# Conditioned relative-position attention, gated recurrence and top-one expert feed-forward

A Trainium2 kernel in raw Bass, and a series of changes to it. Each change is traced through the code, then its result is given.

The kernel first loads and transposes inputs and weights, then forms the conditioned activation `yT` and the query, key and value tensors. Attention runs in `GROUPS` = 16 groups of eight head pairs: `pe` fills PSUM banks, the scalar engine takes exponentials, the vector engine adds position terms and normalizes, and relative positions are skewed through the DRAM tensor `skew`. A recurrence of 256 steps follows, unrolled by eight, where `bank[0]` to `bank[2]` hold the gate sums for 128 steps at a time and the `st` tensors keep two slots each. The last phase handles eight tiles of 128 tokens, choosing one expert per token and storing `y_out`. Every ordering between engines is an explicit counting semaphore.

## The inputs

The reference program's inputs, by name, type and shape:

~~~text
x: float32 [4, 256, 128]
fside_Bx1x1024x16_0: float32 [4, 1, 128, 16]
cond_1024: float32 [4, 128]
L0_cond_W: float32 [128, 128]
L0_cond_fc_bias: float32 [128]
L0_attn_Wq: float32 [128, 1024]
L0_attn_Wkv: float32 [128, 2048]
L0_attn_Wo: float32 [1024, 128]
L0_attn_bo: float32 [128]
L0_attn_rel_emb: float32 [129, 64]
L0_cond2_W_z: float32 [128, 128]
L0_cond2_U_z: float32 [128, 128]
L0_cond2_C_z: float32 [128, 128]
L0_cond2_b_z: float32 [128]
L0_cond2_W_r: float32 [128, 128]
L0_cond2_U_r: float32 [128, 128]
L0_cond2_C_r: float32 [128, 128]
L0_cond2_b_r: float32 [128]
L0_cond2_W: float32 [128, 128]
L0_cond2_U: float32 [128, 128]
L0_cond2_C: float32 [128, 128]
L0_cond2_b: float32 [128]
L0_ffn_gate_w: float32 [8, 128]
L0_ffn_w_gate: float32 [8, 64, 128]
L0_ffn_w_up: float32 [8, 64, 128]
L0_ffn_w_down: float32 [8, 128, 64]
~~~

## The kernel

This version passes the check below.

~~~python
from contextlib import ExitStack
import concourse.bass as bass
from concourse import mybir
F32 = mybir.dt.float32
F16 = mybir.dt.float16
BF16 = mybir.dt.bfloat16
U32 = mybir.dt.uint32
ALU = mybir.AluOpType
ACT = mybir.ActivationFunctionType
AX_X = mybir.AxisListType.X
B, T, D = 4, 256, 128
RANK = 16
HEADS, DH = 16, 64
PAIRS = HEADS // 2
INNER = HEADS * DH
POS = 64
CH = 64
NCH = T // CH
GROUPS = NCH * B
RW = 2 * T - 1
EW = T + CH - 1
SCALE = DH ** -0.5
EXPERTS, HID = 8, 64
LOWEST = 3.0e38
SPLIT = 4096.0
UNROLL = 8
TOK = 128
STEPS_TILE = TOK // B
def build(nc, x, side, cond, w_cond, fc_bias, wq, wkv, wo, bo, rel,
          w_z, u_z, c_z, b_z, w_r, u_r, c_r, b_r, w_c, u_c, c_c, b_c,
          gate_w, w_gate, w_up, w_down, out):
    with ExitStack() as ctx:
        def sb(name, shape, dt=F32):
            return ctx.enter_context(nc.sbuf_tensor(name, shape, dt))
        def sem(name):
            return ctx.enter_context(nc.semaphore(name))
        bank = [ctx.enter_context(nc.psum_tensor(f"bank{i}", [128, 512], F32)) for i in range(8)]
        skew = nc.dram_tensor("skew", (PAIRS, 128, EW), F32, kind="Internal").ap()
        ident = sb("ident", [128, 128])
        flip = sb("flip", [128, 128])
        ones4 = sb("ones4", [128, 4])
        x_nat = sb("x_nat", [128, B * T // 128, D])
        f_nat = sb("f_nat", [128, B, RANK])
        cond_nat = sb("cond_nat", [B, D])
        w_nat = sb("w_nat", [128, D])
        rel_nat = sb("rel_nat", [128, 2, DH])
        rel_end = sb("rel_end", [128, 2])
        cols = sb("cols", [128, 5])
        wq_sb = sb("wq_sb", [128, INNER])
        wkv_sb = sb("wkv_sb", [128, 2 * INNER])
        wo_sb = sb("wo_sb", [128, PAIRS, D])
        wx = sb("wx", [128, 3, D])
        wu = sb("wu", [128, 3, D])
        wc = sb("wc", [128, 3, D])
        gate_nat = sb("gate_nat", [EXPERTS, D])
        ffn_nat = sb("ffn_nat", [128, 3, 512])
        xT = sb("xT", [128, B * T])
        wT = sb("wT", [128, D])
        condT = sb("condT", [128, B])
        ybias = sb("ybias", [128, B])
        fT = sb("fT", [RANK, B, 128])
        mix = sb("mix", [128, B, D])
        yT = sb("yT", [128, B * T])
        kT = sb("kT", [128, B, PAIRS, T])
        qT = sb("qT", [128, NCH, B, PAIRS, CH])
        v_sb = sb("v_sb", [128, B, PAIRS, 2, 128])
        rext = sb("rext", [128, RW + 1])
        vbias = sb("vbias", [128, 3, B])
        ffnT = sb("ffnT", [128, 3, 512])
        gateT = sb("gateT", [128, EXPERTS])
        qa = sb("qa", [128, 2, 128])
        qb = sb("qb", [128, 2, 128])
        e_sb = sb("e_sb", [128, 4, EW])
        pos = sb("pos", [128, PAIRS, T])
        s_sb = sb("s_sb", [128, 2, T])
        p_sb = sb("p_sb", [128, 2, T])
        pt_sb = sb("pt_sb", [128, 2, T])
        nmax = sb("nmax", [128, PAIRS])
        rsum = sb("rsum", [128, PAIRS])
        rinv = sb("rinv", [128, PAIRS])
        o_sb = sb("o_sb", [128, PAIRS, DH])
        oT = sb("oT", [128, PAIRS, CH])
        x1T = sb("x1T", [128, T, B])
        up32 = sb("up32", [128, D])
        parts = sb("parts", [128, 3, 3, D], BF16)
        uw = sb("uw", [128, 3, 2, 2, 3, D], BF16)
        st = {n: sb(n, [128, 2, B], dt) for n, dt in (
            ("tr", F32), ("tz", F32), ("hh", F32), ("d", F32), ("d8", F32), ("q1", F16), ("q8", F32), ("q2", F16),
            ("b1", F16), ("b8", F32), ("b2", F16), ("z8", F32), ("g1", F16), ("g8", F32), ("g2", F16))}
        hist = x_nat[:, :, :].rearrange("p a d -> p (a d)").rearrange("p (t b) -> p t b", b=B)
        hs = sb("hs", [128, B, STEPS_TILE])
        xs = sb("xs", [128, B, STEPS_TILE])
        lg = sb("lg", [128, EXPERTS])
        top = sb("top", [128, 8])
        idx = sb("idx", [128, 8], U32)
        idxf = sb("idxf", [128, 1])
        rw = sb("rw", [128, 1])
        rw2 = sb("rw2", [128, 1])
        pad = sb("pad", [128, 4])
        iota = sb("iota", [128, EXPERTS])
        mask = sb("mask", [128, EXPERTS])
        gm = sb("gm", [128, EXPERTS, HID])
        um = sb("um", [128, EXPERTS, HID])
        th = sb("th", [128, EXPERTS, HID])
        sg, act_h = th, um
        aT = sb("aT", [128, 4, 128])
        y_out = sb("y_out", [128, D])
        ld = {n: sem(f"ld_{n}") for n in ("x", "cond", "rel", "w", "att", "gru", "ffn")}
        consts = sem("consts")
        setup_pe = sem("setup_pe")
        setup_act = sem("setup_act")
        setup_dve = sem("setup_dve")
        dve_self = sem("dve_self")
        kqv_pe, kqv_act, kqv_dve = sem("kqv_pe"), sem("kqv_act"), sem("kqv_dve")
        qa_ready, qb_ready = sem("qa_ready"), sem("qb_ready")
        qr_done, e_ready = sem("qr_done"), sem("e_ready")
        e_stored = [sem(f"e_stored{u}") for u in range(PAIRS)]
        pos_in = [sem(f"pos_in{u}") for u in range(PAIRS)]
        qk_done, s_ready, p_ready = sem("qk_done"), sem("s_ready"), sem("p_ready")
        t_done, pt_ready, pv_done, o_ready = sem("t_done"), sem("pt_ready"), sem("pv_done"), sem("o_ready")
        rinv_ready = sem("rinv_ready")
        ot_done, oT_ready, wo_done, x1_ready = sem("ot_done"), sem("oT_ready"), sem("wo_done"), sem("x1_ready")
        u_self = sem("u_self")
        gru_init = sem("gru_init")
        xp_done = sem("xp_done")
        r_pre, z_pre, c_pre = sem("r_pre"), sem("z_pre"), sem("c_pre")
        tr_ok, tz_ok, hh_ok = sem("tr_ok"), sem("tz_ok"), sem("hh_ok")
        q1_ok, q8_ok, q2_ok = sem("q1_ok"), sem("q8_ok"), sem("q2_ok")
        b1_ok, b8_ok, b2_ok, z8_ok = sem("b1_ok"), sem("b8_ok"), sem("b2_ok"), sem("z8_ok")
        g1_ok, g8_ok, g2_ok, d8_ok, d_ok = sem("g1_ok"), sem("g8_ok"), sem("g2_ok"), sem("d8_ok"), sem("d_ok")
        hist_ok = sem("hist_ok")
        hs_ok, lg_done, gu_done, th_ok = sem("hs_ok"), sem("lg_done"), sem("gu_done"), sem("th_ok")
        rwt_ok, fdve, at_done, aT_ok, y_done, y_ok = (sem("rwt_ok"), sem("fdve"), sem("at_done"), sem("aT_ok"),
                                                      sem("y_done"), sem("y_ok"))
        act_free = sem("act_free")
        stored = sem("stored")
        block = ctx.enter_context(nc.Block())
        col = lambda v: v.rearrange("(p a) -> p a", a=1)
        def kqv_out(item, src, copy):
            kind, a, s = item
            if kind == "k":
                return copy(kT[:, 2 * s:2 * s + 2, a, :], src[:, :].rearrange("p (b n) -> p b n", b=2))
            if kind == "q":
                return copy(qT[:, :, 2 * s:2 * s + 2, a, :], src[:, :].rearrange("p (b c n) -> p c b n", b=2, c=NCH))
            return copy(v_sb[:, a // 2, 4 * s:4 * s + 4, a % 2, :], src[:, :].rearrange("p (h d) -> p h d", h=4))
        @block.sync
        def _(sp):
            sp.dma_start(x_nat[:, :, :], x.rearrange("b (a p) d -> p (b a) d", p=128)).then_inc(ld["x"], 16)
            sp.dma_start(f_nat[:, :, :], side.rearrange("b a p r -> p (b a) r")).then_inc(ld["cond"], 16)
            sp.dma_start(cond_nat[:, :], cond).then_inc(ld["cond"], 16)
            sp.dma_start(w_nat[:, :], w_cond).then_inc(ld["cond"], 16)
            for k, vec in enumerate((fc_bias, bo, b_r, b_z, b_c)):
                sp.dma_start(cols[:, k:k + 1], col(vec)).then_inc(ld["cond"], 16)
            for e in range(2):
                sp.dma_start(rel_nat[:, e, :], rel[0:128, :]).then_inc(ld["rel"], 16)
                sp.dma_start(rel_end[e * DH:(e + 1) * DH, 0:1], rel[2 * POS:2 * POS + 1, :].rearrange("a d -> d a")).then_inc(ld["rel"], 16)
                sp.dma_start(rel_end[e * DH:(e + 1) * DH, 1:2], rel[0:1, :].rearrange("a d -> d a")).then_inc(ld["rel"], 16)
            def skew_unit(g, u):
                sp.wait_ge(e_ready, g * PAIRS + u + 1)
                sp.dma_start(skew[u], e_sb[:, u % 4, :]).then_inc(e_stored[u], 16)
            def unskew_unit(g, u):
                sp.wait_ge(e_stored[u], g * 16 + 16)
                for e in range(2):
                    src = skew[u, e * CH:(e + 1) * CH, :].copy()
                    src = bass.AP(tensor=src.tensor, offset=src.offset + CH - 1, ap=[[EW - 1, CH], [1, T]])
                    sp.dma_start(pos[e * CH:(e + 1) * CH, u, :], src).then_inc(pos_in[u], 16)
            def skew_group(g):
                for u in range(PAIRS + 1):
                    if u < PAIRS:
                        skew_unit(g, u)
                    if u:
                        unskew_unit(g, u - 1)
            skew_group(0)
            with sp.Fori(0, GROUPS - 1) as i:
                skew_group(i + 1)
            with sp.Fori(0, B * T // TOK) as i:
                row = sp.snap(i * STEPS_TILE)
                sp.wait_ge(y_ok, i + 1)
                for b in range(B):
                    sp.dma_start(out[b, bass.ds(row, STEPS_TILE), :],
                                 y_out[b * STEPS_TILE:(b + 1) * STEPS_TILE, :]).then_inc(stored, 16)
            sp.wait_ge(stored, 16 * B * B * T // TOK)
        @block.gpsimd
        def _(pool):
            pool.memset(ident[:, :], 0.0).then_inc(consts, 1)
            pool.memset(flip[:, :], 0.0).then_inc(consts, 1)
            pool.memset(qa[:, :, :], 0.0).then_inc(consts, 1)
            pool.memset(qb[:, :, :], 0.0).then_inc(consts, 1)
            for e in range(EXPERTS):
                pool.memset(iota[:, e:e + 1], float(e))
            pool.memset(rext[:, :], 0.0).then_inc(consts, 1)
            pool.wait_ge(consts, 5)
            pool.affine_select(out=ident[:, :], in_=ident[:, :], compare_op=ALU.not_equal, fill=1.0,
                               base=0, pattern=[[-1, 128]], channel_multiplier=1).then_inc(consts, 1)
            pool.affine_select(out=flip[:, :], in_=flip[:, :], compare_op=ALU.not_equal, fill=1.0,
                               base=-127, pattern=[[1, 128]], channel_multiplier=1).then_inc(consts, 1)
            def stage(dst, ready, used, g, u, first):
                n = g * PAIRS + u
                if not (first and u < 2):
                    pool.wait_ge(used, n - 1)
                for e in range(2):
                    h = slice(e * DH, (e + 1) * DH)
                    ins = pool.tensor_copy(dst[h, u % 2, e * CH:(e + 1) * CH], qT2[h, bass.ds(n * CH, CH)])
                ins.then_inc(ready, 1)
            qT2 = qT[:, :, :, :, :].rearrange("p c b h n -> p (c b h n)")
            pool.wait_ge(kqv_act, KQV_ACT)
            pool.wait_ge(kqv_dve, KQV_DVE)
            for u in range(PAIRS):
                stage(qa, qa_ready, qr_done, 0, u, True)
            def both(i, u):
                stage(qa, qa_ready, qr_done, i + 1, u, False)
            for u in range(PAIRS):
                both(0, u)
                stage(qb, qb_ready, qk_done, 0, u, True)
            with pool.Fori(1, GROUPS - 1) as i:
                for u in range(PAIRS):
                    both(i, u)
                    stage(qb, qb_ready, qk_done, i, u, False)
            for u in range(PAIRS):
                stage(qb, qb_ready, qk_done, GROUPS - 1, u, False)
            with pool.Fori(0, T // UNROLL) as i:
                for k in range(UNROLL):
                    pool.wait_ge(d_ok, i * UNROLL + k + 2)
                    pool.tensor_copy(hist[:, bass.ds(i * UNROLL + k, 1), :], st["d"][:, k % 2:k % 2 + 1, :]).then_inc(hist_ok, 1)
        @block.tensor
        def _(pe):
            mm = pe.matmul
            pe.wait_ge(consts, 7)
            pe.wait_ge(ld["x"], 16)
            for s in range(2):
                for k in range(4):
                    ins = pe.transpose(bank[s][:, k * 128:(k + 1) * 128], x_nat[:, s * 4 + k, :], ident[:, :])
                ins.then_inc(setup_pe, 1)
            pe.wait_ge(ld["cond"], 128)
            pe.transpose(bank[2][:, 0:128], w_nat[:, :], ident[:, :])
            pe.transpose(bank[2][:, 128:128 + B], cond_nat[:, :], ident[0:B, 0:B]).then_inc(setup_pe, 1)
            for b in range(B):
                ins = pe.transpose(bank[3][0:RANK, b * 128:(b + 1) * 128], f_nat[:, b, :], ident[:, :])
            ins.then_inc(setup_pe, 1)
            pe.wait_ge(ld["rel"], 96)
            pe.transpose(bank[4][:, 0:128], rel_nat[:, :, :].rearrange("p a d -> p (a d)"), flip[:, :]).then_inc(setup_pe, 1)
            pe.wait_ge(setup_act, 2)
            for b in range(B):
                ins = mm(bank[5][:, b * 128:(b + 1) * 128], fT[:, b, :], fT[:, b, :], start=True, stop=True)
            ins.then_inc(setup_pe, 1)
            pe.wait_ge(setup_dve, 5)
            pe.wait_ge(setup_act, 3)
            for b in range(B):
                mm(bank[7 - b][:, 0:T], mix[:, b, :], xT[:, b * T:(b + 1) * T],
                   start=True, stop=True).then_inc(setup_pe, 1)
            pe.wait_ge(ld["ffn"], 64)
            for j in range(3):
                for k in range(4):
                    ins = pe.transpose(bank[j][:, k * 128:(k + 1) * 128], ffn_nat[:, j, k * 128:(k + 1) * 128], ident[:, :])
                ins.then_inc(setup_pe, 1)
            pe.wait_ge(ld["gru"], 144)
            pe.transpose(bank[3][:, 0:EXPERTS], gate_nat[:, :], ident[0:EXPERTS, 0:EXPERTS])
            for k in range(3):
                ins = mm(bank[3][:, 16 + 4 * k:20 + 4 * k], wc[:, k, :], condT[:, :], start=True, stop=True)
            ins.then_inc(setup_pe, 1)
            pe.wait_ge(ld["att"], 48)
            pe.wait_ge(setup_act, 7)
            pe.wait_ge(setup_dve, SETUP_DVE)
            pe.wait_ge(setup_act, SETUP_ACT)
            for n, (kind, a, s) in enumerate(KQV):
                if n >= 8:
                    pe.wait_ge(*((kqv_act, n // 2 - 3) if n % 2 == 0 else (kqv_dve, (n - 1) // 2 - 3)))
                half = slice(s * 512, (s + 1) * 512)
                if kind == "k":
                    ins = mm(bank[n % 8][:, :], wkv_sb[:, a * 128:(a + 1) * 128], yT[:, half], start=True, stop=True)
                elif kind == "q":
                    ins = mm(bank[n % 8][:, :], wq_sb[:, a * 128:(a + 1) * 128], yT[:, half], start=True, stop=True)
                else:
                    ins = mm(bank[n % 8][:, :], yT[:, a * 128:(a + 1) * 128], wkv_sb[:, INNER + s * 512:INNER + (s + 1) * 512],
                             start=True, stop=True)
                ins.then_inc(kqv_pe, 1)
            kT2 = kT[:, :, :, :].rearrange("p b h n -> p (b h n)")
            v2 = v_sb[:, :, :, :, :].rearrange("p b h r d -> p (b h r d)")
            def positions(g, u, first):
                n = g * PAIRS + u
                pe.wait_ge(qa_ready, n + 1)
                if not (first and u < 2):
                    pe.wait_ge(e_ready, n - 1)
                mm(bank[u % 2][:, 0:EW], qa[:, u % 2, :], rext[:, bass.ds(T - CH - (g // B) * CH, EW)],
                   start=True, stop=True).then_inc(qr_done, 1)
            def scores(g, u, first):
                n = g * PAIRS + u
                pe.wait_ge(qb_ready, n + 1)
                if not (first and u < 2):
                    pe.wait_ge(s_ready, n - 1)
                mm(bank[2 + u % 2][:, 0:T], qb[:, u % 2, :], kT2[:, bass.ds(((g % B) * PAIRS + u) * T, T)],
                   start=True, stop=True).then_inc(qk_done, 1)
            def transpose_p(g, u, first):
                n = g * PAIRS + u
                pe.wait_ge(p_ready, n + 1)
                if not (first and u < 2):
                    pe.wait_ge(o_ready, n - 1)
                for r in range(2):
                    ins = pe.transpose(bank[4 + u % 2][:, r * 128:(r + 1) * 128], p_sb[:, u % 2, r * 128:(r + 1) * 128], ident[:, :])
                ins.then_inc(t_done, 1)
            def values(g, u):
                n = g * PAIRS + u
                pe.wait_ge(pt_ready, n + 1)
                for r in range(2):
                    ins = mm(bank[4 + u % 2][:, T:T + 128], pt_sb[:, u % 2, r * 128:(r + 1) * 128],
                             v2[:, bass.ds((((g % B) * PAIRS + u) * 2 + r) * 128, 128)], start=(r == 0), stop=(r == 1))
                ins.then_inc(pv_done, 1)
            def project(g):
                pe.wait_ge(o_ready, g * PAIRS + PAIRS)
                for u in range(0, PAIRS, 2):
                    ins = pe.transpose(bank[6][:, u * 64:u * 64 + 128], o_sb[:, u:u + 2, :].rearrange("p u d -> p (u d)"), ident[:, :])
                ins.then_inc(ot_done, 1)
                pe.wait_ge(oT_ready, g * 4 + 4)
                for u in range(PAIRS):
                    ins = mm(bank[7][:, 0:CH], wo_sb[:, u, :], oT[:, u, :], start=(u == 0), stop=(u == PAIRS - 1))
                ins.then_inc(wo_done, 1)
            def group(g, ahead, first):
                for u in range(PAIRS + 2):
                    if u < PAIRS:
                        if ahead:
                            positions(g + 1, u, False)
                        scores(g, u, first)
                    if 1 <= u <= PAIRS:
                        transpose_p(g, u - 1, first)
                    if u >= 2:
                        values(g, u - 2)
                if not first:
                    pe.wait_ge(x1_ready, g)
                project(g)
            pe.wait_ge(kqv_act, KQV_ACT)
            pe.wait_ge(kqv_dve, KQV_DVE)
            for u in range(PAIRS):
                positions(0, u, True)
            group(0, True, True)
            with pe.Fori(1, GROUPS - 1) as i:
                group(i, True, False)
            group(GROUPS - 1, False, False)
            x1f = x1T[:, :, :].rearrange("p t b -> p (t b)")
            pe.wait_ge(x1_ready, GROUPS)
            pe.wait_ge(gru_init, 6)
            with pe.Fori(0, 2) as c:
                pe.wait_ge(hh_ok, c * 128)
                for k in range(3):
                    mm(bank[k][:, :], wx[:, k, :], x1f[:, bass.ds(c * 512, 512)], start=True, stop=True)
                    mm(bank[k][:, :], ident[:, :], vbias[:, k:k + 1, :].broadcast_to([128, 128, B]), start=False, stop=True,
                       skip_group_check=True)
                with pe.Fori(0, 128 // UNROLL) as i:
                    for k in range(UNROLL):
                        t = c * 128 + i * UNROLL + k
                        w = bass.ds((i * UNROLL + k) * B, B)
                        now, before = k % 2, 1 - k % 2
                        def product(gate, use, low, operand):
                            for j in range(3):
                                last = mm(bank[gate][:, w], uw[:, gate, use, low, j, :], operand, start=False, stop=True,
                                          skip_group_check=True)
                            return last
                        if True:
                            pe.wait_ge(b1_ok, t + 1)
                            product(0, 1, 0, st["b1"][:, before, :])
                            product(1, 1, 0, st["b1"][:, before, :])
                            pe.wait_ge(b2_ok, t + 1)
                            product(0, 1, 1, st["b2"][:, before, :])
                            product(1, 1, 1, st["b2"][:, before, :])
                        pe.wait_ge(g1_ok, t + 1)
                        product(0, 0, 0, st["g1"][:, before, :])
                        product(1, 0, 0, st["g1"][:, before, :])
                        pe.wait_ge(g2_ok, t + 1)
                        product(0, 0, 1, st["g2"][:, before, :]).then_inc(r_pre, 1)
                        product(1, 0, 1, st["g2"][:, before, :]).then_inc(z_pre, 1)
                        pe.wait_ge(q1_ok, t + 1)
                        product(2, 0, 0, st["q1"][:, now, :])
                        pe.wait_ge(q2_ok, t + 1)
                        product(2, 0, 1, st["q2"][:, now, :]).then_inc(c_pre, 1)
            pe.wait_ge(hh_ok, T)
            with pe.Fori(0, B * T // TOK) as i:
                hflat = hs[:, :, :].rearrange("p b t -> p (b t)")
                pe.wait_ge(hs_ok, i + 1)
                pe.wait_ge(fdve, i * FD)
                mm(bank[3][:, 0:EXPERTS], hflat, gateT[:, :], start=True, stop=True).then_inc(lg_done, 1)
                mm(bank[4][:, :], hflat, ffnT[:, 0, :], start=True, stop=True).then_inc(gu_done, 1)
                mm(bank[5][:, :], hflat, ffnT[:, 1, :], start=True, stop=True).then_inc(gu_done, 1)
                mm(bank[6][:, 0:D], xs[:, :, :].rearrange("p b t -> p (b t)"), ident[:, :], start=True, stop=False)
                pe.wait_ge(fdve, i * FD + FD - 1)
                for k in range(4):
                    ins = pe.transpose(bank[7][:, k * 128:(k + 1) * 128],
                                       act_h[:, 2 * k:2 * k + 2, :].rearrange("p e n -> p (e n)"), ident[:, :])
                ins.then_inc(at_done, 1)
                pe.wait_ge(aT_ok, i + 1)
                for k in range(4):
                    ins = mm(bank[6][:, 0:D], aT[:, k, :], ffnT[:, 2, k * 128:(k + 1) * 128], start=False, stop=(k == 3))
                ins.then_inc(y_done, 1)
        @block.scalar
        def _(act):
            act.dma_start(wkv_sb[:, :], wkv).then_inc(ld["att"], 16)
            act.dma_start(wq_sb[:, :], wq).then_inc(ld["att"], 16)
            act.dma_start(wo_sb[:, :, :], wo.rearrange("(u p) d -> p u d", p=128)).then_inc(ld["att"], 16)
            for k, (w_, u_, c_) in enumerate(((w_r, u_r, c_r), (w_z, u_z, c_z), (w_c, u_c, c_c))):
                act.dma_start(wx[:, k, :], w_).then_inc(ld["gru"], 16)
                act.dma_start(wu[:, k, :], u_).then_inc(ld["gru"], 16)
                act.dma_start(wc[:, k, :], c_).then_inc(ld["gru"], 16)
            act.dma_start(gate_nat[:, :], gate_w).then_inc(ld["ffn"], 16)
            for j, w_ in enumerate((w_gate, w_up)):
                act.dma_start(ffn_nat[:, j, :].rearrange("p (a d) -> p a d", a=4),
                              w_.rearrange("e n d -> (e n) d").rearrange("(a p) d -> p a d", p=128)).then_inc(ld["ffn"], 16)
            act.dma_start(ffn_nat[:, 2, :].rearrange("p (e n) -> p e n", e=EXPERTS),
                          w_down.rearrange("e d n -> d e n")).then_inc(ld["ffn"], 16)
            cp = lambda o, i: act.activation(o, i, ACT.Copy)
            act.wait_ge(setup_pe, 3)
            cp(wT[:, :], bank[2][:, 0:128]).then_inc(setup_act, 1)
            act.wait_ge(setup_pe, 4)
            cp(fT[:, :, :].rearrange("p b n -> p (b n)"), bank[3][0:RANK, :]).then_inc(setup_act, 1)
            act.wait_ge(setup_pe, 5)
            cp(rext[:, T - POS:T + POS], bank[4][:, 0:128]).then_inc(setup_act, 1)
            act.wait_ge(setup_dve, 3)
            for b in range(B):
                act.wait_ge(setup_pe, 7 + b)
                act.activation(yT[:, b * T:(b + 1) * T], bank[7 - b][:, 0:T], ACT.Gelu,
                               bias=ybias[:, b:b + 1]).then_inc(setup_act, 1)
            for j in range(3):
                act.wait_ge(setup_pe, 11 + j)
                cp(ffnT[:, j, :], bank[j][:, :]).then_inc(setup_act, 1)
            for n, item in enumerate(KQV):
                if n % 2 == 0:
                    act.wait_ge(kqv_pe, n + 1)
                    kqv_out(item, bank[n % 8], cp).then_inc(kqv_act, 1)
            def move_e(g, u, first):
                n = g * PAIRS + u
                act.wait_ge(qr_done, n + 1)
                if not (first and u < 4):
                    act.wait_ge(e_stored[(u - 4) % PAIRS], 16 * g + (16 if u >= 4 else 0))
                cp(e_sb[:, u % 4, :], bank[u % 2][:, 0:EW]).then_inc(e_ready, 1)
            def exps(g, u, first):
                n = g * PAIRS + u
                act.wait_ge(s_ready, n + 1)
                if not (first and u < 2):
                    act.wait_ge(t_done, n - 1)
                act.activation(p_sb[:, u % 2, :], s_sb[:, u % 2, :], ACT.Exp, bias=nmax[:, u:u + 1], scale=-1.0,
                               accum_out=rsum[:, u:u + 1]).then_inc(p_ready, 1)
            def project(g):
                act.wait_ge(ot_done, g + 1)
                for odd in range(2):
                    for e in range(2):
                        cp(oT[e * DH:(e + 1) * DH, odd::2, :],
                           bank[6][odd * DH:(odd + 1) * DH, :].rearrange("p (u n) -> p u n", u=4)[:, :, e * CH:(e + 1) * CH]).then_inc(oT_ready, 1)
            def group(g, ahead, first):
                for u in range(PAIRS):
                    exps(g, u, first)
                    if ahead:
                        move_e(g + 1, u, False)
                project(g)
            for u in range(PAIRS):
                move_e(0, u, True)
            group(0, True, True)
            with act.Fori(1, GROUPS - 1) as i:
                group(i, True, False)
            group(GROUPS - 1, False, False)
            with act.Fori(0, 2) as c:
                with act.Fori(0, 128 // UNROLL) as i:
                    for k in range(UNROLL):
                        t = c * 128 + i * UNROLL + k
                        w = bass.ds((i * UNROLL + k) * B, B)
                        now = k % 2
                        act.wait_ge(r_pre, t + 1)
                        act.activation(st["tr"][:, now, :], bank[0][:, w], ACT.Tanh, scale=0.5).then_inc(tr_ok, 1)
                        act.wait_ge(z_pre, t + 1)
                        act.activation(st["tz"][:, now, :], bank[1][:, w], ACT.Tanh, scale=0.5).then_inc(tz_ok, 1)
                        act.wait_ge(c_pre, t + 1)
                        act.activation(st["hh"][:, now, :], bank[2][:, w], ACT.Tanh).then_inc(hh_ok, 1)
            with act.Fori(0, B * T // TOK) as i:
                act.wait_ge(hist_ok, i * STEPS_TILE + STEPS_TILE)
                act.wait_ge(y_done, i)
                act.activation(hs[:, :, :], hist[:, bass.ds(i * STEPS_TILE, STEPS_TILE), :].rearrange("p t b -> p b t"),
                               ACT.Copy, scale=0.5)
                cp(xs[:, :, :], x1T[:, bass.ds(i * STEPS_TILE, STEPS_TILE), :].rearrange("p t b -> p b t")).then_inc(hs_ok, 1)
                act.wait_ge(fdve, i * FD + 2)
                act.activation(rw[:, :], top[:, 0:1], ACT.Tanh, scale=0.5).then_inc(rwt_ok, 1)
                act.wait_ge(fdve, i * FD + 7)
                act.activation(th[:, :, :], gm[:, :, :], ACT.Tanh, scale=0.5).then_inc(th_ok, 1)
                act.wait_ge(at_done, i + 1)
                cp(aT[:, :, :].rearrange("p a n -> p (a n)"), bank[7][:, :]).then_inc(aT_ok, 1)
        @block.vector
        def _(dve):
            cp = dve.tensor_copy
            count = [0]
            def link(ins):
                count[0] += 1
                ins.then_inc(dve_self, 1)
                dve.wait_ge(dve_self, count[0])
            dve.wait_ge(setup_pe, 1)
            cp(xT[:, 0:512], bank[0][:, :]).then_inc(setup_dve, 1)
            dve.wait_ge(setup_pe, 3)
            cp(xT[:, 512:1024], bank[1][:, :])
            dve.wait_ge(setup_act, 1)
            cp(condT[:, :], bank[2][:, 128:128 + B]).then_inc(setup_dve, 1)
            dve.wait_ge(setup_dve, 2)
            dve.tensor_scalar(ybias[:, :], condT[:, :], cols[:, 0:1], None, ALU.add).then_inc(setup_dve, 1)
            dve.wait_ge(setup_pe, 6)
            dve.wait_ge(setup_act, 1)
            for b in range(B):
                ins = dve.scalar_tensor_tensor(mix[:, b, :], bank[5][:, b * 128:(b + 1) * 128], 1.0 / (D * RANK), wT[:, :],
                                               ALU.mult, ALU.add)
            ins.then_inc(setup_dve, 2)
            dve.wait_ge(consts, 5)
            dve.tensor_scalar(rext[:, 0:T - POS], rext[:, 0:T - POS], rel_end[:, 0:1], None, ALU.add).then_inc(setup_dve, 1)
            dve.tensor_scalar(rext[:, T + POS:RW], rext[:, T + POS:RW], rel_end[:, 1:2], None, ALU.add).then_inc(setup_dve, 1)
            dve.wait_ge(setup_pe, 14)
            cp(gateT[:, :], bank[3][:, 0:EXPERTS]).then_inc(setup_dve, 1)
            for k in range(3):
                dve.tensor_scalar(vbias[:, k, :], bank[3][:, 16 + 4 * k:20 + 4 * k], cols[:, 2 + k:3 + k], None,
                                  ALU.add).then_inc(setup_dve, 1)
            for n, item in enumerate(KQV):
                if n % 2 == 1:
                    dve.wait_ge(kqv_pe, n + 1)
                    kqv_out(item, bank[n % 8], cp).then_inc(kqv_dve, 1)
            for k in range(3):
                link(cp(parts[:, k, 0, :], wu[:, k, :]))
                link(dve.tensor_tensor(up32[:, :], wu[:, k, :], parts[:, k, 0, :], ALU.subtract))
                link(cp(parts[:, k, 1, :], up32[:, :]))
                link(dve.tensor_tensor(parts[:, k, 2, :], up32[:, :], parts[:, k, 1, :], ALU.subtract))
                for use, s in enumerate((0.5, -0.25) if k < 2 else (0.25,)):
                    for low in range(2):
                        ins = dve.tensor_scalar(uw[:, k, use, low, :, :], parts[:, k, :, :], s / SPLIT ** low, None, ALU.mult)
            ins.then_inc(gru_init, 1)
            def scores(g, u, first):
                n = g * PAIRS + u
                dve.wait_ge(qk_done, n + 1)
                dve.wait_ge(pos_in[u], 32 * g + 32)
                if not (first and u < 2):
                    dve.wait_ge(p_ready, n - 1)
                dve.memset(pad[:, u % 2:u % 2 + 1], 0.0)
                dve.tensor_tensor_reduce(out=s_sb[:, u % 2, :], in0=bank[2 + u % 2][:, 0:T], in1=pos[:, u, :], scale=-SCALE,
                                         scalar=LOWEST, op0=ALU.add, op1=ALU.min, accum_out=nmax[:, u:u + 1]).then_inc(s_ready, 1)
            def move_pt(g, u, first):
                n = g * PAIRS + u
                dve.wait_ge(t_done, n + 1)
                if not (first and u < 2):
                    dve.wait_ge(pv_done, n - 1)
                cp(pt_sb[:, u % 2, :], bank[4 + u % 2][:, 0:T]).then_inc(pt_ready, 1)
                dve.reciprocal(rinv[:, u:u + 1], rsum[:, u:u + 1]).then_inc(rinv_ready, 1)
            def normalize(g, u, first):
                n = g * PAIRS + u
                dve.wait_ge(pv_done, n + 1)
                dve.wait_ge(rinv_ready, n + 1)
                if u == 0 and not first:
                    dve.wait_ge(ot_done, g)
                for e in range(2):
                    h = slice(e * CH, (e + 1) * CH)
                    ins = dve.tensor_scalar(o_sb[h, u, :], bank[4 + u % 2][h, T + e * DH:T + (e + 1) * DH], rinv[h, u:u + 1],
                                            None, ALU.mult)
                ins.then_inc(o_ready, 1)
            def group(g, first):
                for u in range(PAIRS + 2):
                    if u < PAIRS:
                        scores(g, u, first)
                    if 1 <= u <= PAIRS:
                        move_pt(g, u - 1, first)
                    if u >= 2:
                        normalize(g, u - 2, first)
                dve.wait_ge(wo_done, g + 1)
                dve.scalar_tensor_tensor(x1f[:, bass.DynSlice((g // B) * CH * B + g % B, CH, B)], bank[7][:, 0:CH], cols[:, 1:2],
                                         xT[:, bass.ds((g % B) * T + (g // B) * CH, CH)], ALU.add, ALU.add).then_inc(x1_ready, 1)
            x1f = x1T[:, :, :].rearrange("p t b -> p (t b)")
            group(0, True)
            with dve.Fori(1, GROUPS) as i:
                group(i, False)
            for n in ("d", "d8"):
                dve.memset(st[n][:, 1, :], 0.0).then_inc(gru_init, 1)
            for n, s in (("b1", b1_ok), ("b2", b2_ok), ("g1", g1_ok), ("g2", g2_ok)):
                dve.memset(st[n][:, 1, :], 0.0).then_inc(s, 1)
            dve.memset(st["b8"][:, 1, :], 0.0).then_inc(gru_init, 3)
            dve.wait_ge(gru_init, 6)
            dve.memset(st["z8"][:, 1, :], 0.0).then_inc(d_ok, 1)
            def split(part, full, low_out, now, full_ok, low_ok):
                pass
            with dve.Fori(0, T // UNROLL) as i:
                for k in range(UNROLL):
                    t = i * UNROLL + k
                    now, before = k % 2, 1 - k % 2
                    s = {n: a[:, now, :] for n, a in st.items()}
                    prev = {n: a[:, before, :] for n, a in st.items()}
                    stt = dve.scalar_tensor_tensor
                    dve.wait_ge(d_ok, t + 1)
                    dve.wait_ge(tr_ok, t + 1)
                    dve.wait_ge(c_pre, t)
                    stt(s["q1"], s["tr"], 1.0, prev["d"], ALU.add, ALU.mult).then_inc(q1_ok, 1)
                    stt(s["q8"], s["tr"], 1.0, prev["d8"], ALU.add, ALU.mult).then_inc(q8_ok, 1)
                    dve.wait_ge(q8_ok, t + 1)
                    stt(s["q2"], s["q1"], -SPLIT, s["q8"], ALU.mult, ALU.add).then_inc(q2_ok, 1)
                    dve.wait_ge(tz_ok, t + 1)
                    stt(s["b1"], s["tz"], -1.0, prev["d"], ALU.add, ALU.mult).then_inc(b1_ok, 1)
                    stt(s["b8"], s["tz"], -1.0, prev["d8"], ALU.add, ALU.mult).then_inc(b8_ok, 1)
                    dve.tensor_scalar(s["z8"], s["tz"], 1.0, SPLIT, ALU.add, ALU.mult).then_inc(z8_ok, 1)
                    dve.wait_ge(b8_ok, t + 1)
                    stt(s["b2"], s["b1"], -SPLIT, s["b8"], ALU.mult, ALU.add).then_inc(b2_ok, 1)
                    dve.wait_ge(hh_ok, t + 1)
                    dve.wait_ge(z8_ok, t + 1)
                    stt(s["g1"], s["tz"], 1.0, s["hh"], ALU.add, ALU.mult).then_inc(g1_ok, 1)
                    dve.tensor_tensor(s["g8"], s["z8"], s["hh"], ALU.mult).then_inc(g8_ok, 1)
                    dve.wait_ge(g8_ok, t + 1)
                    stt(s["g2"], s["g1"], -SPLIT, s["g8"], ALU.mult, ALU.add).then_inc(g2_ok, 1)
                    stt(s["d8"], s["b8"], -0.5, s["g8"], ALU.mult, ALU.add).then_inc(d8_ok, 1)
                    dve.wait_ge(d8_ok, t + 1)
                    dve.wait_ge(hist_ok, t)
                    dve.tensor_scalar(s["d"], s["d8"], 1.0 / SPLIT, None, ALU.mult).then_inc(d_ok, 1)
            with dve.Fori(0, B * T // TOK) as i:
                n = [0]
                def step(ins, wait=True):
                    n[0] += 1
                    ins.then_inc(fdve, 1)
                    if wait:
                        dve.wait_ge(fdve, i * FD + n[0])
                dve.wait_ge(lg_done, i + 1)
                step(cp(lg[:, :], bank[3][:, 0:EXPERTS]))
                dve.memset(pad[:, 2:3], 0.0)
                step(dve.max(top[:, :], lg[:, :]))
                dve.memset(pad[:, 3:4], 0.0)
                step(dve.max_index(idx[:, :], top[:, :], lg[:, :]))
                step(cp(idxf[:, :], idx[:, 0:1]))
                dve.wait_ge(rwt_ok, i + 1)
                step(dve.tensor_scalar(rw2[:, :], rw[:, :], 0.5, 0.5, ALU.mult, ALU.add))
                step(dve.tensor_scalar(mask[:, :], iota[:, :], idxf[:, :], rw2[:, :], ALU.is_equal, ALU.mult))
                dve.wait_ge(gu_done, 2 * i + 2)
                m3 = mask[:, :].unsqueeze(2).broadcast_to([128, EXPERTS, HID])
                pre = lambda k: bank[k][:, :].rearrange("p (e n) -> p e n", e=EXPERTS)
                step(dve.tensor_tensor(gm[:, :, :], pre(4), m3, ALU.mult))
                step(dve.tensor_tensor(um[:, :, :], pre(5), m3, ALU.mult))
                dve.wait_ge(th_ok, i + 1)
                step(dve.scalar_tensor_tensor(sg[:, :, :], th[:, :, :], 1.0, gm[:, :, :], ALU.add, ALU.mult))
                step(dve.scalar_tensor_tensor(act_h[:, :, :], sg[:, :, :], 0.5, um[:, :, :], ALU.mult, ALU.mult))
                assert n[0] == FD - 1
                dve.wait_ge(y_done, i + 1)
                dve.wait_ge(stored, i * 16 * B)
                ins = cp(y_out[:, :], bank[6][:, 0:D])
                step(ins)
                dve.wait_ge(fdve, i * FD + FD)
                dve.memset(idxf[:, :], 0.0).then_inc(y_ok, 1)
KQV = [("q", a, s) for a in range(PAIRS) for s in range(2)] + [("k", a, s) for a in range(PAIRS) for s in range(2)] \
    + [("v", a, s) for a in range(B * T // 128) for s in range(2)]
KQV_ACT = (len(KQV) + 1) // 2
KQV_DVE = len(KQV) // 2
SETUP_ACT = 10
SETUP_DVE = 11
FD = 11
_INS = ['x', 'fside_Bx1x1024x16_0', 'cond_1024', 'L0_cond_W', 'L0_cond_fc_bias', 'L0_attn_Wq', 'L0_attn_Wkv', 'L0_attn_Wo',
        'L0_attn_bo', 'L0_attn_rel_emb', 'L0_cond2_W_z', 'L0_cond2_U_z', 'L0_cond2_C_z', 'L0_cond2_b_z', 'L0_cond2_W_r',
        'L0_cond2_U_r', 'L0_cond2_C_r', 'L0_cond2_b_r', 'L0_cond2_W', 'L0_cond2_U', 'L0_cond2_C', 'L0_cond2_b',
        'L0_ffn_gate_w', 'L0_ffn_w_gate', 'L0_ffn_w_up', 'L0_ffn_w_down']
def kernel(**inputs):
    import numpy as _np
    import concourse.bacc as _bacc
    from concourse import mybir as _mybir
    from concourse.bass_utils import run_bass_kernel_spmd as _run
    nc = _bacc.Bacc("TRN2", target_bir_lowering=False, num_devices=1)
    arrays, args = {}, []
    for name in _INS:
        a = _np.ascontiguousarray(inputs[name])
        arrays[f"in_{name}"] = a
        args.append(nc.dram_tensor(f"in_{name}", a.shape, _mybir.dt.from_np(a.dtype), kind="ExternalInput").ap())
    out = nc.dram_tensor("out", (B, T, D), _mybir.dt.float32, kind="ExternalOutput").ap()
    build(nc, *args, out)
    r = _run(nc, [arrays], core_ids=[0])
    return r.results[0]["out"]
~~~

## The check

Each version is built for the chip and then run in the instruction-level simulator with its race detector on. The run must end, and the outputs must be finite and agree with the reference within bounds. A version can fail by a data race (a PSUM bank conflict among them), a semaphore race, a deadlock, NaN or inf, wrong values, a read of memory that it has not written, or a refusal by the build. The simulator fills memory that was never written with NaN and refuses most reads of bytes that still belong to an earlier tile.

## Change 1, to the kernel above

~~~diff
--- before.py
+++ after.py
@@ -339,7 +339,7 @@
             pe.wait_ge(x1_ready, GROUPS)
             pe.wait_ge(gru_init, 6)
             with pe.Fori(0, 2) as c:
-                pe.wait_ge(hh_ok, c * 128)
+                pe.wait_ge(g1_ok, c * 128 + 1)
                 for k in range(3):
                     mm(bank[k][:, :], wx[:, k, :], x1f[:, bass.ds(c * 512, 512)], start=True, stop=True)
                     mm(bank[k][:, :], ident[:, :], vbias[:, k:k + 1, :].broadcast_to([128, 128, B]), start=False, stop=True,
@@ -354,13 +354,12 @@
                                 last = mm(bank[gate][:, w], uw[:, gate, use, low, j, :], operand, start=False, stop=True,
                                           skip_group_check=True)
                             return last
-                        if True:
-                            pe.wait_ge(b1_ok, t + 1)
-                            product(0, 1, 0, st["b1"][:, before, :])
-                            product(1, 1, 0, st["b1"][:, before, :])
-                            pe.wait_ge(b2_ok, t + 1)
-                            product(0, 1, 1, st["b2"][:, before, :])
-                            product(1, 1, 1, st["b2"][:, before, :])
+                        pe.wait_ge(b1_ok, t + 1)
+                        product(0, 1, 0, st["b1"][:, before, :])
+                        product(1, 1, 0, st["b1"][:, before, :])
+                        pe.wait_ge(b2_ok, t + 1)
+                        product(0, 1, 1, st["b2"][:, before, :])
+                        product(1, 1, 1, st["b2"][:, before, :])
                         pe.wait_ge(g1_ok, t + 1)
                         product(0, 0, 0, st["g1"][:, before, :])
                         product(1, 0, 0, st["g1"][:, before, :])
~~~

The change makes `pe` wait on `g1_ok` at `c * 128 + 1` instead of `hh_ok` at `c * 128` before it refills the gate banks, and drops an `if True:`. Two things are to be checked: whether `g1_ok` at that count implies every Tanh read of `bank[0]` to `bank[2]` has finished, and whether the unindented products keep their order behind `b1_ok` and `b2_ok`.

`g1_ok` receives one count from the memset of `st["g1"]` and one from each step's `g1` instruction. For `c` = 1 the wait asks for 129, which is the memset plus steps 0 to 127. Before step 127's `g1` the vector engine has passed `tr_ok`, `tz_ok` and `hh_ok` at 128, and each of those counts one finished Tanh on its bank. All 384 Tanh reads are therefore done, and step 128's Tanh waits for `r_pre` at 129, which `pe` raises only after the refill. The count is reachable, since step 127 needs nothing from `pe` beyond `c_pre` at 128, which the first chunk raises.

For `c` = 0 the wait asks for 1. The memset gives it, ahead of the `b8` memset that completes `gru_init` at 6, and no Tanh has been issued yet.

`if True:` is resolved while the program is being built, so the same instructions are emitted. `b1_ok` at `t + 1` still precedes both `b1` products, and `b2_ok` at `t + 1` both `b2` products. Their operands and slots are unchanged.

Verdict: it passes the check.

Result: the version passed the check.

## Change 2, on top of change 1

~~~diff
--- before.py
+++ after.py
@@ -97,6 +97,7 @@
         rw = sb("rw", [128, 1])
         rw2 = sb("rw2", [128, 1])
         pad = sb("pad", [128, 4])
+        hist_pad = sb("hist_pad", [128, 1])
         iota = sb("iota", [128, EXPERTS])
         mask = sb("mask", [128, EXPERTS])
         gm = sb("gm", [128, EXPERTS, HID])
@@ -189,6 +190,7 @@
             for e in range(EXPERTS):
                 pool.memset(iota[:, e:e + 1], float(e))
             pool.memset(rext[:, :], 0.0).then_inc(consts, 1)
+            pool.memset(hist_pad[:, :], 0.0).then_inc(hist_ok, 2)
             pool.wait_ge(consts, 5)
             pool.affine_select(out=ident[:, :], in_=ident[:, :], compare_op=ALU.not_equal, fill=1.0,
                                base=0, pattern=[[-1, 128]], channel_multiplier=1).then_inc(consts, 1)
@@ -371,10 +373,11 @@
                         pe.wait_ge(q2_ok, t + 1)
                         product(2, 0, 1, st["q2"][:, now, :]).then_inc(c_pre, 1)
             pe.wait_ge(hh_ok, T)
-            with pe.Fori(0, B * T // TOK) as i:
+            def tile(i, first):
                 hflat = hs[:, :, :].rearrange("p b t -> p (b t)")
                 pe.wait_ge(hs_ok, i + 1)
-                pe.wait_ge(fdve, i * FD)
+                if not first:
+                    pe.wait_ge(fdve, i * FD)
                 mm(bank[3][:, 0:EXPERTS], hflat, gateT[:, :], start=True, stop=True).then_inc(lg_done, 1)
                 mm(bank[4][:, :], hflat, ffnT[:, 0, :], start=True, stop=True).then_inc(gu_done, 1)
                 mm(bank[5][:, :], hflat, ffnT[:, 1, :], start=True, stop=True).then_inc(gu_done, 1)
@@ -388,6 +391,9 @@
                 for k in range(4):
                     ins = mm(bank[6][:, 0:D], aT[:, k, :], ffnT[:, 2, k * 128:(k + 1) * 128], start=False, stop=(k == 3))
                 ins.then_inc(y_done, 1)
+            tile(0, True)
+            with pe.Fori(1, B * T // TOK) as i:
+                tile(i, False)
         @block.scalar
         def _(act):
             act.dma_start(wkv_sb[:, :], wkv).then_inc(ld["att"], 16)
@@ -465,9 +471,10 @@
                         act.activation(st["tz"][:, now, :], bank[1][:, w], ACT.Tanh, scale=0.5).then_inc(tz_ok, 1)
                         act.wait_ge(c_pre, t + 1)
                         act.activation(st["hh"][:, now, :], bank[2][:, w], ACT.Tanh).then_inc(hh_ok, 1)
-            with act.Fori(0, B * T // TOK) as i:
-                act.wait_ge(hist_ok, i * STEPS_TILE + STEPS_TILE)
-                act.wait_ge(y_done, i)
+            def tile(i, first):
+                act.wait_ge(hist_ok, i * STEPS_TILE + STEPS_TILE + 2)
+                if not first:
+                    act.wait_ge(y_done, i)
                 act.activation(hs[:, :, :], hist[:, bass.ds(i * STEPS_TILE, STEPS_TILE), :].rearrange("p t b -> p b t"),
                                ACT.Copy, scale=0.5)
                 cp(xs[:, :, :], x1T[:, bass.ds(i * STEPS_TILE, STEPS_TILE), :].rearrange("p t b -> p b t")).then_inc(hs_ok, 1)
@@ -477,6 +484,9 @@
                 act.activation(th[:, :, :], gm[:, :, :], ACT.Tanh, scale=0.5).then_inc(th_ok, 1)
                 act.wait_ge(at_done, i + 1)
                 cp(aT[:, :, :].rearrange("p a n -> p (a n)"), bank[7][:, :]).then_inc(aT_ok, 1)
+            tile(0, True)
+            with act.Fori(1, B * T // TOK) as i:
+                tile(i, False)
         @block.vector
         def _(dve):
             cp = dve.tensor_copy
@@ -599,9 +609,9 @@
                     stt(s["g2"], s["g1"], -SPLIT, s["g8"], ALU.mult, ALU.add).then_inc(g2_ok, 1)
                     stt(s["d8"], s["b8"], -0.5, s["g8"], ALU.mult, ALU.add).then_inc(d8_ok, 1)
                     dve.wait_ge(d8_ok, t + 1)
-                    dve.wait_ge(hist_ok, t)
+                    dve.wait_ge(hist_ok, t + 1)
                     dve.tensor_scalar(s["d"], s["d8"], 1.0 / SPLIT, None, ALU.mult).then_inc(d_ok, 1)
-            with dve.Fori(0, B * T // TOK) as i:
+            def tile(i, first):
                 n = [0]
                 def step(ins, wait=True):
                     n[0] += 1
@@ -628,11 +638,15 @@
                 step(dve.scalar_tensor_tensor(act_h[:, :, :], sg[:, :, :], 0.5, um[:, :, :], ALU.mult, ALU.mult))
                 assert n[0] == FD - 1
                 dve.wait_ge(y_done, i + 1)
-                dve.wait_ge(stored, i * 16 * B)
+                if not first:
+                    dve.wait_ge(stored, i * 16 * B)
                 ins = cp(y_out[:, :], bank[6][:, 0:D])
                 step(ins)
                 dve.wait_ge(fdve, i * FD + FD)
                 dve.memset(idxf[:, :], 0.0).then_inc(y_ok, 1)
+            tile(0, True)
+            with dve.Fori(1, B * T // TOK) as i:
+                tile(i, False)
 KQV = [("q", a, s) for a in range(PAIRS) for s in range(2)] + [("k", a, s) for a in range(PAIRS) for s in range(2)] \
     + [("v", a, s) for a in range(B * T // 128) for s in range(2)]
 KQV_ACT = (len(KQV) + 1) // 2
~~~

The change raises `hist_ok` by two through a `hist_pad` memset, moves the thresholds on it, and peels the first `tile` on three engines. Two things are to be checked: whether `hist_ok` at `t + 1` means gpsimd has copied the `st["d"]` slot about to be overwritten, and whether `tile(0, True)` and its loop leave `fdve`, `y_done` and `stored` at the counts their waiters expect.

Step `t` writes slot `t % 2` of `st["d"]`, which last held the value of step `t - 2`. `hist_ok` gains two from the `hist_pad` memset and one per copied step. `dve.wait_ge(hist_ok, t + 1)` thus guarantees at least `t - 1` finished copies, and each Q7 core works in queue order, so these are steps 0 to `t - 2`. The slot has been copied before it is overwritten. Steps 0 and 1 need counts 1 and 2, which the memset supplies, so `d_ok` climbs and copying starts. The `hs` reader asks for 34 at tile 0 and 258 at tile 7; 256 copies plus two make 258.

On each of the three engines `tile(0, True)` and the loop from 1 make eight bodies. The skipped thresholds, `i * FD`, `i` and `i * 16 * B`, are all zero at `i` = 0. Each tile adds 11 to `fdve` and one to `y_done`, and its four stores add 64 to `stored`. Tile 1 therefore waits for 11, 1 and 64, exactly what tile 0 leaves, and the final wait in `sync` is 512, eight times 64.

Verdict: it passes the check.

Result: the version passed the check.

## Change 3, on top of change 2

~~~diff
--- before.py
+++ after.py
@@ -341,7 +341,7 @@
             pe.wait_ge(x1_ready, GROUPS)
             pe.wait_ge(gru_init, 6)
             with pe.Fori(0, 2) as c:
-                pe.wait_ge(g1_ok, c * 128 + 1)
+                pe.wait_ge(hh_ok, c * 128)
                 for k in range(3):
                     mm(bank[k][:, :], wx[:, k, :], x1f[:, bass.ds(c * 512, 512)], start=True, stop=True)
                     mm(bank[k][:, :], ident[:, :], vbias[:, k:k + 1, :].broadcast_to([128, 128, B]), start=False, stop=True,
@@ -356,12 +356,13 @@
                                 last = mm(bank[gate][:, w], uw[:, gate, use, low, j, :], operand, start=False, stop=True,
                                           skip_group_check=True)
                             return last
-                        pe.wait_ge(b1_ok, t + 1)
-                        product(0, 1, 0, st["b1"][:, before, :])
-                        product(1, 1, 0, st["b1"][:, before, :])
-                        pe.wait_ge(b2_ok, t + 1)
-                        product(0, 1, 1, st["b2"][:, before, :])
-                        product(1, 1, 1, st["b2"][:, before, :])
+                        if True:
+                            pe.wait_ge(b1_ok, t + 1)
+                            product(0, 1, 0, st["b1"][:, before, :])
+                            product(1, 1, 0, st["b1"][:, before, :])
+                            pe.wait_ge(b2_ok, t + 1)
+                            product(0, 1, 1, st["b2"][:, before, :])
+                            product(1, 1, 1, st["b2"][:, before, :])
                         pe.wait_ge(g1_ok, t + 1)
                         product(0, 0, 0, st["g1"][:, before, :])
                         product(1, 0, 0, st["g1"][:, before, :])
@@ -579,8 +580,6 @@
             dve.memset(st["b8"][:, 1, :], 0.0).then_inc(gru_init, 3)
             dve.wait_ge(gru_init, 6)
             dve.memset(st["z8"][:, 1, :], 0.0).then_inc(d_ok, 1)
-            def split(part, full, low_out, now, full_ok, low_ok):
-                pass
             with dve.Fori(0, T // UNROLL) as i:
                 for k in range(UNROLL):
                     t = i * UNROLL + k
@@ -590,7 +589,6 @@
                     stt = dve.scalar_tensor_tensor
                     dve.wait_ge(d_ok, t + 1)
                     dve.wait_ge(tr_ok, t + 1)
-                    dve.wait_ge(c_pre, t)
                     stt(s["q1"], s["tr"], 1.0, prev["d"], ALU.add, ALU.mult).then_inc(q1_ok, 1)
                     stt(s["q8"], s["tr"], 1.0, prev["d8"], ALU.add, ALU.mult).then_inc(q8_ok, 1)
                     dve.wait_ge(q8_ok, t + 1)
~~~

The change returns the gate-bank refill wait to `hh_ok`, restores `if True:`, and removes the empty `split` and the vector wait on `c_pre`. Two things are to be checked: whether `hh_ok` at `c * 128` covers all Tanh reads of `bank[0]` to `bank[2]`, and whether the remaining waits order writes of `st["q1"]` and `st["q2"]` after the products that read those slots.

On the scalar engine each step issues the `tr`, `tz` and `hh` Tanh in that order, and only the third raises `hh_ok`. The PSUM page of the Trainium skill states that this engine's queue is strict FIFO and that matmuls complete in program order. `hh_ok` at 128 therefore stands behind the reads of `bank[0]`, `bank[1]` and `bank[2]` for steps 0 to 127, and the next Tanh needs `r_pre` at 129, raised after the refill. For `c` = 0 the threshold is 0, when no Tanh has been issued. `if True:` emits the same instructions.

Step `t` writes slot `t % 2` of `q1` and `q2`, whose last readers are the gate 2 products of step `t - 2`. The vector engine passed `hh_ok` at `t` in step `t - 1`. The Tanh behind that count had waited for `c_pre` at `t`, raised by the last `q2` product of step `t - 1`. Matmul order puts step `t - 2`'s products before it, so both slots are free, and the deleted wait on `c_pre` at `t` was already satisfied.

Verdict: it passes the check.

Result: the version passed the check.

## Change 4, to the kernel above

~~~diff
--- before.py
+++ after.py
@@ -570,8 +570,6 @@
             dve.memset(st["b8"][:, 1, :], 0.0).then_inc(gru_init, 3)
             dve.wait_ge(gru_init, 6)
             dve.memset(st["z8"][:, 1, :], 0.0).then_inc(d_ok, 1)
-            def split(part, full, low_out, now, full_ok, low_ok):
-                pass
             with dve.Fori(0, T // UNROLL) as i:
                 for k in range(UNROLL):
                     t = i * UNROLL + k
@@ -581,7 +579,6 @@
                     stt = dve.scalar_tensor_tensor
                     dve.wait_ge(d_ok, t + 1)
                     dve.wait_ge(tr_ok, t + 1)
-                    dve.wait_ge(c_pre, t)
                     stt(s["q1"], s["tr"], 1.0, prev["d"], ALU.add, ALU.mult).then_inc(q1_ok, 1)
                     stt(s["q8"], s["tr"], 1.0, prev["d8"], ALU.add, ALU.mult).then_inc(q8_ok, 1)
                     dve.wait_ge(q8_ok, t + 1)
~~~

The change deletes the empty `split` function and the vector engine's wait on `c_pre` at the head of each recurrent step. Two things are to be checked: whether `tr_ok` and earlier waits still place each write of `st["q1"]` and `st["q2"]` after the products reading that slot, and whether rewrites of `st["b1"]` and `st["g1"]` stay behind the products that read them.

Step `t` writes `q1` and `q2` into slot `t % 2`, last read by the gate 2 products of step `t - 2`. Before writing, the vector engine passes `tr_ok` at `t + 1`. That Tanh had waited for `r_pre` at `t + 1`, which `pe` raises on a gate 0 product of step `t`. The TensorE page of the Trainium skill says matmuls start and complete in program order, so every product of steps `t - 1` and `t - 2` has finished. Besides, `hh_ok` at `t`, passed in step `t - 1`, already implied `c_pre` at `t`; the deleted wait ordered nothing further.

`b1` and `g1` are written to slot `t % 2` as well, but `pe` reads them one step later through `before`. The value from step `t - 2` is read in step `t - 1`, and those products precede the `r_pre` product of step `t`. Step `t`'s own products read the other slot, since `UNROLL` = 8 keeps `k % 2` equal to `t % 2`. Both rewrites stay behind their readers.

Verdict: it passes the check.

Result: the version passed the check.

## Change 5, to the kernel above

~~~diff
--- before.py
+++ after.py
@@ -96,7 +96,7 @@
         idxf = sb("idxf", [128, 1])
         rw = sb("rw", [128, 1])
         rw2 = sb("rw2", [128, 1])
-        pad = sb("pad", [128, 4])
+        pad = sb("pad", [128, 1])
         iota = sb("iota", [128, EXPERTS])
         mask = sb("mask", [128, EXPERTS])
         gm = sb("gm", [128, EXPERTS, HID])
@@ -244,11 +244,11 @@
                 ins = mm(bank[5][:, b * 128:(b + 1) * 128], fT[:, b, :], fT[:, b, :], start=True, stop=True)
             ins.then_inc(setup_pe, 1)
             pe.wait_ge(setup_dve, 5)
-            pe.wait_ge(setup_act, 3)
             for b in range(B):
-                mm(bank[7 - b][:, 0:T], mix[:, b, :], xT[:, b * T:(b + 1) * T],
+                mm(bank[6 + b // 2][:, (b % 2) * 256:(b % 2 + 1) * 256], mix[:, b, :], xT[:, b * T:(b + 1) * T],
                    start=True, stop=True).then_inc(setup_pe, 1)
             pe.wait_ge(ld["ffn"], 64)
+            pe.wait_ge(setup_act, 3)
             for j in range(3):
                 for k in range(4):
                     ins = pe.transpose(bank[j][:, k * 128:(k + 1) * 128], ffn_nat[:, j, k * 128:(k + 1) * 128], ident[:, :])
@@ -341,8 +341,8 @@
             with pe.Fori(0, 2) as c:
                 pe.wait_ge(hh_ok, c * 128)
                 for k in range(3):
-                    mm(bank[k][:, :], wx[:, k, :], x1f[:, bass.ds(c * 512, 512)], start=True, stop=True)
-                    mm(bank[k][:, :], ident[:, :], vbias[:, k:k + 1, :].broadcast_to([128, 128, B]), start=False, stop=True,
+                    mm(bank[k][:, :], wx[:, k, :], x1f[:, bass.ds(c * 512, 512)], start=True, stop=False)
+                    mm(bank[k][:, :], ident[:, :], vbias[:, k:k + 1, :].broadcast_to([128, 128, B]), start=False, stop=False,
                        skip_group_check=True)
                 with pe.Fori(0, 128 // UNROLL) as i:
                     for k in range(UNROLL):
@@ -351,7 +351,7 @@
                         now, before = k % 2, 1 - k % 2
                         def product(gate, use, low, operand):
                             for j in range(3):
-                                last = mm(bank[gate][:, w], uw[:, gate, use, low, j, :], operand, start=False, stop=True,
+                                last = mm(bank[gate][:, w], uw[:, gate, use, low, j, :], operand, start=False, stop=False,
                                           skip_group_check=True)
                             return last
                         if True:
@@ -414,7 +414,7 @@
             act.wait_ge(setup_dve, 3)
             for b in range(B):
                 act.wait_ge(setup_pe, 7 + b)
-                act.activation(yT[:, b * T:(b + 1) * T], bank[7 - b][:, 0:T], ACT.Gelu,
+                act.activation(yT[:, b * T:(b + 1) * T], bank[6 + b // 2][:, (b % 2) * 256:(b % 2 + 1) * 256], ACT.Gelu,
                                bias=ybias[:, b:b + 1]).then_inc(setup_act, 1)
             for j in range(3):
                 act.wait_ge(setup_pe, 11 + j)
@@ -490,7 +490,6 @@
             cp(xT[:, 0:512], bank[0][:, :]).then_inc(setup_dve, 1)
             dve.wait_ge(setup_pe, 3)
             cp(xT[:, 512:1024], bank[1][:, :])
-            dve.wait_ge(setup_act, 1)
             cp(condT[:, :], bank[2][:, 128:128 + B]).then_inc(setup_dve, 1)
             dve.wait_ge(setup_dve, 2)
             dve.tensor_scalar(ybias[:, :], condT[:, :], cols[:, 0:1], None, ALU.add).then_inc(setup_dve, 1)
@@ -527,7 +526,7 @@
                 dve.wait_ge(pos_in[u], 32 * g + 32)
                 if not (first and u < 2):
                     dve.wait_ge(p_ready, n - 1)
-                dve.memset(pad[:, u % 2:u % 2 + 1], 0.0)
+                dve.memset(pad[:, :], 0.0)
                 dve.tensor_tensor_reduce(out=s_sb[:, u % 2, :], in0=bank[2 + u % 2][:, 0:T], in1=pos[:, u, :], scale=-SCALE,
                                          scalar=LOWEST, op0=ALU.add, op1=ALU.min, accum_out=nmax[:, u:u + 1]).then_inc(s_ready, 1)
             def move_pt(g, u, first):
@@ -611,9 +610,9 @@
                         dve.wait_ge(fdve, i * FD + n[0])
                 dve.wait_ge(lg_done, i + 1)
                 step(cp(lg[:, :], bank[3][:, 0:EXPERTS]))
-                dve.memset(pad[:, 2:3], 0.0)
+                dve.memset(pad[:, :], 0.0)
                 step(dve.max(top[:, :], lg[:, :]))
-                dve.memset(pad[:, 3:4], 0.0)
+                dve.memset(pad[:, :], 0.0)
                 step(dve.max_index(idx[:, :], top[:, :], lg[:, :]))
                 step(cp(idxf[:, :], idx[:, 0:1]))
                 dve.wait_ge(rwt_ok, i + 1)
~~~

The change packs the `mix` products two per bank, moves or drops `setup_act` waits, sets `stop=False` in the recurrent matmuls, and shrinks `pad` to one column. Two things are to be checked: whether the Gelu reads of `bank[6]` and `bank[7]` are safe from the second product written there, and whether Tanh may read `bank[0]` to `bank[2]` with no matmul marked `stop=True`.

The product for `b` raises `setup_pe` to `7 + b`, and Gelu for `b` waits for that count. Products 0 and 1 both write `bank[6]`, in columns 0 to 255 and 256 to 511. Gelu 0 may start at 7 while product 1 is still writing the same bank, and `pe` waits for no Gelu between them; `bank[7]` repeats this. That is a fault, but the products need `setup_dve` at 5, which includes the `condT` copy, so an earlier place is met first. Tanh is ordered by `r_pre`, `z_pre` and `c_pre`, and on the chip the last-matmul flag has no effect on the data.

The earlier place is `bank[2]`. The scalar engine copies columns 0 to 127 into `wT` after `setup_pe` reaches 3. The vector engine waits for the same 3, copies `bank[1]`, then copies columns 128 to 131 into `condT`, with the `setup_act` wait removed. Both read partitions 0 to 127 of one bank with no order between them. The PSUM page of the Trainium skill counts two engines' reads of one bank and quadrant as a collision, even on disjoint columns.

Verdict: it fails with a data race.

Result: the version failed with a data race.

~~~text
PsumBankConflict: PSUM bank conflict (core 0): Activation READ(bank2) and the earlier DVE READ(bank2) both use PSUM bank 2, partitions 0-31, and nothing orders them: the earlier instruction is DVE instruction #3 and engine Activation is only synchronized with DVE instructions through #0. Two engines may not access one 2048-byte PSUM bank within the same 32-partition quadrant at the same time, reads included and whether or not their bytes overlap (here partitions 0-127 on DVE and 0-127 on Activation): the bank is one single-ported RAM per partition and the hardware does not arbitrate. On trn2 the NEFF runs to completion and NRT reports TRAINIUM_NC_ERROR_TYPE_PSUM_COLLISION (NRT_EXEC_COMPLETED_WITH_ERR, code 1004), a colliding read can return corrupted data and a colliding Activation or DVE write is mostly dropped; measured for every pairing of a PE write, an Activation read or write and a DVE read or write in one block, clean across quadrants and across banks. Order the two with a semaphore wait, or put them on different banks. (neuron-cc's scheduler fences such pairs, in a pass concourse does not run; Tile serializes the accesses to each PSUM bank.)
[cut]
~~~

## Change 6, to the kernel above

~~~diff
--- before.py
+++ after.py
@@ -600,9 +600,9 @@
                     stt(s["g2"], s["g1"], -SPLIT, s["g8"], ALU.mult, ALU.add).then_inc(g2_ok, 1)
                     stt(s["d8"], s["b8"], -0.5, s["g8"], ALU.mult, ALU.add).then_inc(d8_ok, 1)
                     dve.wait_ge(d8_ok, t + 1)
-                    dve.wait_ge(hist_ok, t)
+                    dve.wait_ge(hist_ok, t + 1)
                     dve.tensor_scalar(s["d"], s["d8"], 1.0 / SPLIT, None, ALU.mult).then_inc(d_ok, 1)
-            with dve.Fori(0, B * T // TOK) as i:
+            def tile(i, first):
                 n = [0]
                 def step(ins, wait=True):
                     n[0] += 1
~~~

The change raises the vector engine's `hist_ok` threshold to `t + 1` and replaces the header of its last loop with `def tile(i, first):`. Two things are to be checked: whether `hist_ok` can reach `t + 1` before step `t` writes `st["d"]` and raises `d_ok`, and whether the body of `tile` is executed for every tile so that `fdve` and `y_ok` reach their awaited counts.

`hist_ok` starts at 0 and is raised only by gpsimd's copies into `hist`, one per step. At step 0 the vector engine now needs `hist_ok` at 1 before it writes `st["d"]`. The first copy waits for `d_ok` at `i * UNROLL + k + 2` = 2. `d_ok` holds 1 from the `z8` memset, and its second count comes from that same `st["d"]` write. The vector engine waits for gpsimd's first copy, and gpsimd waits for the vector engine's first write: the circle is closed at step 0.

The others then stop behind it. `pe` finishes the update and reset products of step 1 and waits for `q1_ok` at 2; the scalar engine waits for `c_pre` at 2.

`def tile(i, first):` takes over the loop's body, and no line calls it. No instruction of the last phase is emitted on the vector engine, so `fdve` and `y_ok` would stay at 0 while `sync` waits for `y_ok` at 1. This second fault lies after the recurrence, whose step 0 the vector engine never finishes.

Verdict: it deadlocks.

Result: the version deadlocked.

~~~text
DeadlockException: Deadlock detected!
simulate(): machine quiescent with 6 timeline(s) still parked — deadlock:
  Core 0: DVE waits for PL, PL waits for DVE.
  The program has branches, so an instruction said to be still to come may never run.
  Core 0: DVE is stuck at I-2835 (TensorScalarPtr, kernel.py:604): hist_ok (Sem168) is 0 and must be >= 1. PL I-622 (TensorCopy, kernel.py:224) would add 1, but comes 1 instruction after I-3071, where PL is stuck; 7 more instructions would add to it.
  Core 0: PL is stuck at I-3071 (FusedRegOps, just before kernel.py:224): d_ok (Sem167) is 1 and must be >= 2. DVE I-2835 (TensorScalarPtr, kernel.py:604) would add 1, but DVE is stuck at it; 7 more instructions would add to it.
[cut]
~~~

## Change 7, on top of change 2

~~~diff
--- before.py
+++ after.py
@@ -579,8 +579,6 @@
             dve.memset(st["b8"][:, 1, :], 0.0).then_inc(gru_init, 3)
             dve.wait_ge(gru_init, 6)
             dve.memset(st["z8"][:, 1, :], 0.0).then_inc(d_ok, 1)
-            def split(part, full, low_out, now, full_ok, low_ok):
-                pass
             with dve.Fori(0, T // UNROLL) as i:
                 for k in range(UNROLL):
                     t = i * UNROLL + k
@@ -590,7 +588,6 @@
                     stt = dve.scalar_tensor_tensor
                     dve.wait_ge(d_ok, t + 1)
                     dve.wait_ge(tr_ok, t + 1)
-                    dve.wait_ge(c_pre, t)
                     stt(s["q1"], s["tr"], 1.0, prev["d"], ALU.add, ALU.mult).then_inc(q1_ok, 1)
                     stt(s["q8"], s["tr"], 1.0, prev["d8"], ALU.add, ALU.mult).then_inc(q8_ok, 1)
                     dve.wait_ge(q8_ok, t + 1)
~~~

The change deletes the unused `split` and the vector engine's per-step wait on `c_pre`, leaving the other recurrent waits as they are. Two things are to be checked: whether `st["q1"]` and `st["q2"]` are rewritten only after the products reading those slots have finished, and whether `hist_ok` at `t + 1` alone keeps each `st["d"]` slot intact until gpsimd has copied it.

The gate 2 products of step `t - 2` are the last readers of the `q1` and `q2` slot that step `t` rewrites. In step `t - 1` the vector engine passed `dve.wait_ge(hh_ok, t + 1)` with its own index, that is `hh_ok` at `t`. The Tanh behind that count waited for `c_pre` at `t`, raised by the final `q2` product of step `t - 1`. Matmuls complete in program order, so the products of step `t - 2` ended earlier. The write follows its readers, and `c_pre` at `t` holds without a wait of its own.

`st["d"]` has two slots, and step `t` overwrites the value of step `t - 2`. `hist_ok` is two from `hist_pad` plus one per copy, so `t + 1` means at least `t - 1` copies, in order, the last being step `t - 2`. At step 2, for instance, the count 3 is two plus the copy of step 0. `c_pre` counts products on `pe`, and no product reads `st["d"]`; the vector engine's own reads of the slot, in `q1` and `b1` of step `t - 1`, come before the `st["d"]` write of that step, which the wait for `d_ok` at `t + 1` at the head of step `t` covers. The slot stays intact.

Verdict: it passes the check.

Result: the version passed the check.
